# A change to a kernel

A Trainium2 kernel in raw Bass. Each change is traced through the code before it is run; then its result is given, and at the end why.

## The inputs

The reference program's inputs, by name, type and shape:

~~~text
x: float32 [3125, 64]
src: int32 [103125]
dst: int32 [103125]
edge_attr_16: float32 [103125, 16]
edge_attr_64: float32 [103125, 64]
edge_attr_9: float32 [103125, 9]
L0_gnn_W_in: float32 [64, 128]
L0_gnn_b_in: float32 [128]
L0_gnn_eW1: float32 [4, 256, 64]
L0_gnn_eb1: float32 [4, 64]
L0_gnn_eW2: float32 [4, 64, 64]
L0_gnn_eb2: float32 [4, 64]
L0_gnn_nW1: float32 [4, 192, 128]
L0_gnn_nb1: float32 [4, 128]
L0_gnn_nW2: float32 [4, 128, 128]
L0_gnn_nb2: float32 [4, 128]
L0_gnn_W_out: float32 [128, 64]
L0_gnn_b_out: float32 [64]
L1_gnn_Wq: float32 [64, 128]
L1_gnn_Cqk: float32 [64, 9, 128]
L1_gnn_Cv: float32 [64, 9, 128]
L1_gnn_k_w1: float32 [64, 64]
L1_gnn_k_b1: float32 [64]
L1_gnn_k_w2: float32 [64, 128]
L1_gnn_k_b2: float32 [128]
L1_gnn_v_w1: float32 [64, 64]
L1_gnn_v_b1: float32 [64]
L1_gnn_v_w2: float32 [64, 128]
L1_gnn_v_b2: float32 [128]
L1_gnn_W_out: float32 [128, 64]
L1_gnn_W_self: float32 [64, 64]
L1_gnn_gamma: float32 [64]
L1_gnn_beta: float32 [64]
L2_gnn_W1: float32 [144, 64]
L2_gnn_b1: float32 [64]
L2_gnn_W2: float32 [64, 64]
L2_gnn_b2: float32 [64]
L2_gnn_W3: float32 [128, 64]
L2_gnn_b3: float32 [64]
~~~

## The kernel

This version passes the check below. Parts that the changes do not touch are left out, as marked.

~~~python
from contextlib import ExitStack
import concourse.bass as bass
from concourse import mybir
ALU = mybir.AluOpType
ACT = mybir.ActivationFunctionType
AX = mybir.AxisListType
F32 = mybir.dt.float32
BF16 = mybir.dt.bfloat16
I32 = mybir.dt.int32
P = 128
N = 3125
NE = 103125
# ... lines 13 to 25 left out
GT = 4
GE = GT * P
PER = {"s": 1, "d": 1}
TILES = {o: groups(PER[o]) * PER[o] for o in "sd"}
# ... lines 30 to 34 left out
CH = 5
CHN = CH * P
HALF = CHN // 2
NCH = NB // CH
BIG = 1.0e30
NOKEY = 255
A, S = 16, 9
H, HD = 8, 16
# ... lines 43 to 45 left out
FD = F_NODE + 1
WD = OKV + FD
CHUNK = -(-TILES["d"] // (2 * (LAYERS - 1) * GT)) * GT
# ... lines 49 to 56 left out
KQ = 16
MQ = TILES["d"] // KQ
LQ = MQ * P
assert MQ * KQ == TILES["d"] and KQ * H == P
class Signal:
    def __init__(self, nc, ctx, name):
        self.sem = ctx.enter_context(nc.semaphore("s_" + name))
        self.n = 0
    def at(self, ins, by=1):
        self.n += by
        ins.then_inc(self.sem, by)
class Turn:
    def __init__(self, n, unroll, t, j, fixed):
        self.n, self.u, self.t, self.j, self.fixed = n, unroll, t, j, fixed
# ... lines 71 to 94 left out
def build(nc, x_in, src_in, dst_in, ea16, ea64, ea9, L0_W_in, L0_b_in, L0_eW1, L0_eb1, L0_eW2, L0_eb2, L0_nW1,
# ... lines 96 to 98 left out
    with ExitStack() as ctx:
        signals = {}
        def sig(name):
            if name not in signals:
                signals[name] = Signal(nc, ctx, name)
            return signals[name]
        def sb(name, shape, dt=F32):
            return ctx.enter_context(nc.sbuf_tensor(name, shape, dt))
        def dram(name, shape, dt=F32):
            return nc.dram_tensor(name, shape, dt, kind="Internal").ap()
        PS = ctx.enter_context(nc.psum_tensor("psum", [P, 8 * 512], F32))
        bank = [PS[:, b * 512:(b + 1) * 512] for b in range(8)]
        pe, dve, act, pool, sp = nc.tensor, nc.vector, nc.scalar, nc.gpsimd, nc.sync
        done = sig("dve_step")
        loaded = sig("loaded")
# ... lines 114 to 118 left out
        def step(ins):
            done.at(ins)
            dve.wait_ge(done.sem, done.n)
# ... lines 122 to 125 left out
        def halves(lo):
            return PS[:, lo * 512:(lo + 2) * 512].rearrange("p (k n) -> p k n", k=2)[:, :, 0:HALF]
        ident = sb("ident", [P, P])
        lane = sb("lane", [P, 1])
        node_iota = sb("node_iota", [P, P])
        ones = sb("ones", [P, P])
# ... lines 132 to 141 stand in the diff
        iota_done = sig("iota")
        def constants_pool():
            iota_done.at(pool.iota(node_iota[:], [[1, P]], base=0, channel_multiplier=0, allow_small_or_imprecise_dtypes=True))
            iota_done.at(pool.iota(lane[:], [[0, 1]], base=0, channel_multiplier=1, allow_small_or_imprecise_dtypes=True))
        def constants_dve():
            dve.memset(ones[:], 1.0)
            dve.memset(onesb[:], 1.0)
            dve.wait_ge(iota_done.sem, iota_done.n)
            step(dve.tensor_scalar(ident[:], node_iota[:], lane[:, 0:1], None, ALU.is_equal))
            patterns.at(dve.tensor_scalar(table[:, :, F_OTHER], table[:, :, F_OTHER], lane[:, 0:1], float(NB), ALU.add, ALU.mult))
            dve.tensor_scalar(before[:], node_iota[:], lane[:, 0:1], None, ALU.is_gt)
            dve.tensor_scalar(real[:], lane[:], float(N - (NB - 1) * P), None, ALU.is_lt)
            dve.tensor_copy(is_part[:], ident[0:3, 0:3])
# ... lines 155 to 158 left out
        def split_bias(row3, parts3, work):
            hi, mid, low, left = work
# ... lines 161 to 201 left out
        def tmp(name, shape, dt=F32):
            return pre.enter_context(nc.sbuf_tensor(name, shape, dt))
# ... lines 204 to 232 left out
        gb = tmp("gb", [P, 7])
# ... lines 234 to 245 left out
        sorting = ctx.enter_context(ExitStack())
        def ts(name, shape, dt=F32):
            return sorting.enter_context(nc.sbuf_tensor(name, shape, dt))
# ... lines 249 to 256 left out
        tied = ts("tied", [P, W, P], BF16)
        iota_ps, earlier = bank[2][:, 0:P], bank[2][:, P:2 * P]
        chosen = ts("chosen", [P, W, NB])
# ... lines 260 to 265 stand in the diff
            emptied.at(dve.memset(src[:], NB * P))
            emptied.at(dve.memset(dst[:], NB * P))
# ... lines 268 to 273 stand in the diff
        def edges_sp():
            sp.wait_ge(emptied.sem, 2)
            sp.nop(nofuse=True)
            for t_, in_, there in ((src, src_in, src_in_done), (dst, dst_in, dst_in_done)):
# ... lines 278 to 285 stand in the diff
            act.wait_ge(dst_in_done.sem, dst_in_done.n)
            act.nop(nofuse=True)
            weights_in.at(act.dma_start(kvw1[:, 0:D], L1_k_w1), 16)
# ... lines 289 to 309 left out
        totals, gb_done, gb_rows, rec_set, row_set = sig("totals"), sig("gb"), sig("gb_rows"), sig("rec_set"), sig("row_set")
# ... lines 311 to 315 left out
        def offsets_pe():
            pe.wait_ge(done.sem, done.n)
            pe.matmul(bank[4][:, 0:NB], ones[:], cnt[:], start=True, stop=True)
            totals.at(pe.matmul(bank[5][:, 0:NB], before[:], cnt[:], start=True, stop=True))
        def offsets_dve(o):
            size, GC = PER[o] * P, -(-TILES[o] // (PER[o] * P))
            dve.wait_ge(totals.sem, totals.n)
# ... lines 323 to 355 left out
        def ranks_s_pe(cols, at):
            n_ = cols.stop - cols.start
            for b in range(NB):
                pe.wait_ge(done.sem, places_ready[b])
# ... lines 360 to 394 left out
        def ends_sp(at):
            sp.wait_ge(done.sem, at)
            sp.wait_ge(filled_d.sem, filled_d.n)
            sp.nop(nofuse=True)
            for b in range(0, NB, CH):
                last = nc.values_load_multi_w_load_instructions(
# ... lines 401 to 430 left out
        def digits_of(k, s_):
# ... lines 432 to 434 left out
            dve.tensor_tensor(oh_lo[j][:], iota_ps.unsqueeze(1).broadcast_to([P, W, P]),
                              lo8[:, bass.ds(i * W, W)].unsqueeze(2).broadcast_to([P, W, P]), ALU.is_equal).then_inc(digits.sem, 1)
# ... lines 437 to 448 left out
        def rows_pe():
            pe.wait_ge(done.sem, done.n)
# ... lines 451 to 479 left out
        def totals_pe():
            pe.wait_ge(done.sem, done.n)
# ... lines 482 to 513 left out
        def places_pe():
            pe.wait_ge(done.sem, done.n)
# ... lines 516 to 539 left out
        def places_act():
            def turn(k):
                if k.live(1):
# ... lines 543 to 546 left out
                    act.copy(snap[j][:], bank[4][:, 0:(W + 1) * NB]).then_inc(snapped.sem, 1)
            turns(act, NT8, 2, 5, turn)
        def places_dve():
            def turn(k):
                if k.live(2):
# ... lines 552 to 555 left out
                    dve.tensor_tensor(chosen[:], bank[5][:, 0:W * NB].rearrange("p (t b) -> p t b", b=NB), oh_hi[j][:], ALU.mult).then_inc(picked.sem, 1)
# ... lines 557 to 621 left out
        copied, turned, evicted, product, stored = sig("copied"), sig("turned"), sig("evicted"), sig("product"), sig("stored")
# ... lines 623 to 735 left out
        def h_pe():
            for i in range(NCH):
                if i:
                    pe.wait_ge(evicted.sem, evicted.n + i)
# ... lines 740 to 742 left out
        def h_act():
            for i in range(NCH):
                act.wait_ge(product.sem, product.n + i + 1)
                act.activation(hT[:, i * CHN:(i + 1) * CHN].rearrange("p (k n) -> p k n", k=2), halves(0), ACT.Identity,
                               bias=b_in[:, 0:1]).then_inc(evicted.sem, 1)
# ... lines 748 to 767 left out
        def scatter_s_pool():
# ... lines 769 to 772 left out
            for c in range(EC):
# ... lines 774 to 783 left out
                scattered[j].at(pool.indirect_dma_start(
                    slots["s"], bass.IndirectOffsetOnAxis(ap=row["s"][:, c:c + 1], axis=0), rec_s[:, c, :], None,
                    bounds_check=TILES["s"] * P - 1, oob_is_err=False, engine_sem=described.sem), 16)
# ... lines 787 to 834 left out
        whole, left = TILES["s"] // P, TILES["s"] % P
        table_in, keys_turned, keys_copied, keys_out = sig("table_in"), sig("keys_turned"), sig("keys_copied"), sig("keys_out")
# ... lines 837 to 841 left out
        def table_s_dve():
            dve.wait_ge(table_in.sem, table_in.n)
            dve.tensor_copy(gidx["s"][:], table[:, :, F_OTHER])
            step(dve.tensor_copy(key["s"][:], table[:, :, F_KEY]))
        def keys_pe(o, at):
            pe.wait_ge(done.sem, at)
# ... lines 848 to 869 left out
        def factor_pe():
            pe.wait_ge(done.sem, biases_split)
# ... lines 872 to 903 left out
        def factor_act():
# ... lines 905 to 907 left out
            def turn(k):
# ... lines 909 to 921 left out
                if k.live(5):
# ... lines 923 to 927 left out
                    act.copy(eo[j][:, :, 0:OKV], PS[:, lo * 512:lo * 512 + EW * OKV].rearrange("p (t f) -> p t f", f=OKV)).then_inc(e_out.sem, 1)
# ... lines 929 to 934 left out
                if k.live(3):
# ... lines 936 to 939 left out
                    act.copy(einT[j][:], bank[0][0:D, 0:EW * P]).then_inc(e_turnT.sem, 1)
# ... lines 941 to 970 left out
        oht = sb("oht", [P, W * P])
# ... lines 972 to 974 left out
        def net_buffers(of):
            stack = ctx.enter_context(ExitStack())
            def nb(name, shape, dt=F32):
                return stack.enter_context(nc.sbuf_tensor(f"{name}_{of}", shape, dt))
# ... lines 979 to 983 left out
        chunk = [chunks.enter_context(nc.sbuf_tensor(f"chunk{j}", [P, CHUNK, FD], F32)) for j in range(2)]
        turnedc = [chunks.enter_context(nc.sbuf_tensor(f"turnedc{j}", [GT * FD, CHUNK // GT * P], F32)) for j in range(2)]
        qst_b = chunks.enter_context(nc.sbuf_tensor("qst_b", [P, CH, D], F32))
        def edge_messages(o, local, feature=None, opening={}):
            n, per = TILES[o] // W, PER[o]
# ... lines 989 to 996 left out
            def messages_sp():
                def turn(k):
                    if k.live(0):
                        i, j = k.i(0), k.buf(0)
                        if k.has(0, 2):
                            sp.wait_ge(oht_set.sem, oht_set.n + i - 1)
                            sp.nop(nofuse=True)
# ... lines 1004 to 1009 stand in the diff
                                sp.nop(nofuse=True)
                            sp.dma_start(fe[j][:], slot_rows[:, bass.ds(i * (W * FD), W * FD)]).then_inc(feat_in[j].sem, 16)
                turns(sp, n, depth, lead, turn, AHEAD)
# ... lines 1013 to 1079 left out
            def messages_act():
                def turn(k):
# ... lines 1082 to 1089 left out
                    if feature and k.live(3):
# ... lines 1091 to 1094 left out
                        act.copy(feT[:], bank[4][0:4 * FD, 0:2 * P]).then_inc(fe_kept.sem, 1)
# ... lines 1096 to 1098 left out
                        if k.has(4, 2):
                            act.wait_ge(summed.sem, summed.n + i - 1)
                        act.activation(msg[j][:], bank[2][:, :], ACT.Silu).then_inc(silu2.sem, 1)
# ... lines 1102 to 1107 stand in the diff
                            dve.wait_ge(rows_in[j].sem, rows_in[j].n + (k.uses(0, AHEAD) - 1) * (16 * W))
                        dve.tensor_copy(gi[j][:], gidx[o][:, bass.ds(i * W, W)]).then_inc(gi_set.sem, 1)
                    if k.live(3):
# ... lines 1111 to 1114 left out
                        dve.tensor_scalar(oht[:], kr[j][:], lane[:, 0:1], None, ALU.is_equal).then_inc(oht_set.sem, 1)
                    if k.live(5):
# ... lines 1117 to 1119 left out
                        dve.tensor_tensor(
                            ohs[j][:], node_iota[:].unsqueeze(1).broadcast_to([P, W, P]),
                            key[o][:, bass.ds(i * W, W)].unsqueeze(2).broadcast_to([P, W, P]), ALU.is_equal).then_inc(oh_set.sem, 1)
# ... lines 1123 to 1171 left out
        def blocks_of(eng, o, i, tiles=W):
            ng = tiles // PER[o]
            return nc.values_load_multi_w_load_instructions(
                blk[o][0:1, bass.ds(i * ng, ng)], engines=[eng.engine], min_val=0, max_val=NB - 1,
                skip_runtime_bounds_check_because="each counts those of the NB - 1 inner block ends that lie at or before its group")[1]
        def gather_p(i):
            bl = blocks_of(pe, "s", i)
            for t in range(W):
                ins = pe.matmul(bank[0][:, t * D:(t + 1) * D], oht[:, t * P:(t + 1) * P],
                                ptab[:, bass.ds(bl[t // PER["s"]] * D, D)], start=True, stop=True)
            return ins
# ... lines 1183 to 1188 stand in the diff
                if l:
                    features_out_sp(l)
# ... lines 1191 to 1196 stand in the diff
            def sums_first():
                step(dve.memset(aggT[:], 0.0))
            def chunk_first():
                chunk_dve(l)
                chunk_pe(l)
# ... lines 1202 to 1209 stand in the diff
            z_silu, z2_done, h_set, formed, p_kept, summed_up = (sig(x) for x in ("z_silu", "z2", "h_set", "formed", "p_kept", "x_added"))
            out_ps = bank[6][:, 0:CH * D].rearrange("p (b f) -> p b f", f=D)
            next_ps = PS[:, 6 * 512:6 * 512 + CHN].rearrange("p (b k f) -> p b k f", b=CH, k=2)
            def stage_pe():
# ... lines 1214 to 1217 left out
                def first_of_two(i):
                    if i >= 2:
                        pe.wait_ge(z_silu.sem, z_silu.n + i - 1)
                    for k in range(2):
                        s_ = slice(i * CHN + k * HALF, i * CHN + (k + 1) * HALF)
                        to = bank[2 * (i % 2) + k][:, 0:HALF]
                        pe.matmul(to, m1a[:], hT[:, s_], start=True, stop=False)
                        ins = pe.matmul(to, m1b[:], aggT[:, s_], start=False, stop=True)
# ... lines 1226 to 1234 left out
                def products(i):
# ... lines 1236 to 1238 left out
                    elif i:
                        pe.wait_ge(p_kept.sem, p_kept.n + i)
                        pe.wait_ge(evicted.sem, evicted.n + i)
# ... lines 1242 to 1258 left out
            def stage_act():
                act.wait_ge(m_in.sem, m_in.n)
                def silu(i):
# ... lines 1262 to 1264 left out
                    of = PS[:, 2 * (i % 2) * 512:(2 * (i % 2) + 2) * 512].rearrange("p (k n) -> p k n", k=2)[:, :, 0:HALF]
                    act.activation(z1s[i % 2][:].rearrange("p (k n) -> p k n", k=2), of, ACT.Silu, bias=c1[:, 0:1]).then_inc(z_silu.sem, 1)
                def evict(i):
# ... lines 1268 to 1270 left out
                    act.copy(qsts[i % 2][:], next_ps[:, :, 1, :]).then_inc(evicted.sem, 1)
# ... lines 1272 to 1280 left out
            def stage_dve():
# ... lines 1282 to 1285 left out
                def h(i):
                    dve.wait_ge(z2_done.sem, z2_done.n + i + 1)
                    s_ = hT[:, i * CHN:(i + 1) * CHN].rearrange("p (k n) -> p k n", k=2)
                    dve.scalar_tensor_tensor(s_, halves(4), c2[:, 0:1], s_, ALU.add, ALU.add).then_inc(h_set.sem, 1)
                def keep(i):
                    dve.wait_ge(formed.sem, formed.n + i + 1)
                    dve.tensor_tensor(ptab[:, i * CH * D:(i + 1) * CH * D].rearrange("p (b f) -> p b f", f=D), next_ps[:, :, 0, :],
                                      b1[:].unsqueeze(1).broadcast_to([P, CH, D]), ALU.add).then_inc(p_kept.sem, 1)
                def add(i):
                    dve.wait_ge(formed.sem, formed.n + i + 1)
                    s_ = xn[:, i * CH:(i + 1) * CH, :]
                    dve.tensor_tensor(s_, s_, out_ps, ALU.add).then_inc(summed_up.sem, 1)
# ... lines 1298 to 1306 left out
            def stage_sp():
# ... lines 1308 to 1310 left out
                for i in range(NCH):
                    sp.wait_ge(evicted.sem, evicted.n + i + 1)
# ... lines 1313 to 1333 left out
        features_out = sig("features_out")
# ... lines 1335 to 1372 left out
        def chunk_act(l):
            turned = chunk_turned.n - len(list(chunk_banks(l)))
            act.wait_ge(features_out.sem, features_out.n)
            for m, h, g0, ng in chunk_banks(l):
                act.wait_ge(chunk_turned.sem, turned + m + 1)
                chunk_kept.at(act.copy(turnedc[h][:, g0 * P:(g0 + ng) * P], bank[4 + m % 4][0:GT * FD, 0:ng * P]))
        def features_out_sp(l):
            sp.wait_ge(chunk_kept.sem, chunk_kept.n)
            sp.nop(nofuse=True)
            for h in range(2):
                t0, w = chunk_part(l, h)
                to = shT[:, t0 * P:(t0 + w) * P].rearrange("s (g t e) -> s t g e", t=GT, e=P)
                rows_out.at(sp.dma_start(slot_rows[:, t0 * FD:(t0 + w) * FD], chunk[h][:, 0:w, :].rearrange("p t r -> p (t r)")), 16)
                to_n = nodeT[1 + t0 * P:1 + (t0 + w) * P].rearrange("(a g t e) -> a t g e", a=1, t=GT, e=P)
                for t in range(GT):
                    features_out.at(sp.dma_start(to_n[:, t, :, :], turnedc[h][t * FD + F_NODE:t * FD + F_NODE + 1, 0:w // GT * P].rearrange("s (g e) -> s g e", e=P)), 16)
                    features_out.at(sp.dma_start(to[:, t, :, :], turnedc[h][t * FD + F_SH:t * FD + F_SH + S, 0:w // GT * P].rearrange("s (g e) -> s g e", e=P)), 16)
        def scatters_end():
            for j in range(AHEAD):
                sp.wait_ge(e_gone[j].sem, e_gone[j].n)
            sp.nop(nofuse=True)
# ... lines 1394 to 1399 stand in the diff
        ctx1 = ctx.enter_context(ExitStack())
        def t1(name, shape, dt=F32):
            return ctx1.enter_context(nc.sbuf_tensor(name, shape, dt))
        wq = t1("wq", [D, H * HD])
        cw = t1("cw", [P, KC + 1, OKV])
        wo1 = t1("wo1", [P, D])
        wself = t1("wself", [D, D])
# ... lines 1407 to 1413 stand in the diff
            for half, C in enumerate((L1_Cqk, L1_Cv)):
                o = slice(half * 128, (half + 1) * 128)
                for s in range(S - 1):
                    act.dma_start(cw[s % SQ * DQ:(s % SQ + 1) * DQ, s // SQ * 2:s // SQ * 2 + 2, o],
                                  C[:, s, :].rearrange("(h d) o -> d h o", d=DQ)).then_inc(loaded.sem, 16)
                act.dma_start(cw[0:D, KC, o], C[:, S - 1, :]).then_inc(loaded.sem, 16)
            loaded.n += 16 * (1 + 2 * S)
        def weights1_sp():
            loaded.at(sp.dma_start(wo1[:], L1_W_out), 16)
# ... lines 1423 to 1438 stand in the diff
            for k in range(4):
                loaded.at(sp.dma_start(w1e[k // 2][k * FD + F_ATTR:k * FD + F_ATTR + A, k % 2 * D:(k % 2 + 1) * D], L2_W1[2 * D:2 * D + A, :]), 16)
            loaded.at(sp.dma_start(b1[:], rows(L2_b1)), 16)
            for k in range(2):
                loaded.at(sp.dma_start(w2[k * D:(k + 1) * D, k * D:(k + 1) * D], L2_W2), 16)
            loaded.at(sp.dma_start(b2r[:], L2_b2.partition_broadcast(3)), 16)
            loaded.at(sp.dma_start(w3a, L2_W3[0:D, :]), 16)
            loaded.at(sp.dma_start(w3b, L2_W3[D:2 * D, :]), 16)
            loaded.at(sp.dma_start(b3[:], rows(L2_b3)), 16)
# ... lines 1448 to 1450 left out
        keys_pe("d", done.n)
# ... lines 1452 to 1456 left out
        sp.wait_ge(loaded.sem, loaded.n)
        sp.wait_ge(features_out.sem, features_out.n)
        sp.wait_ge(rows_out.sem, rows_out.n)
        sp.nop(nofuse=True)
# ... lines 1461 to 1468 left out
        def q_pe():
            for m in range(NY):
# ... lines 1471 to 1478 left out
                if m % 2 and i < NCH:
                    if i >= 2:
                        pe.wait_ge(evicted.sem, evicted.n + i - 1)
# ... lines 1482 to 1486 left out
        def q_act():
            for i in range(NCH):
                act.wait_ge(product.sem, product.n + i + 1)
                at = i % 2 * 1024
                act.copy(qtab[:, i * CHN:(i + 1) * CHN], PS[:, at:at + CHN]).then_inc(evicted.sem, 1)
# ... lines 1492 to 1520 left out
        def t2(name, shape, dt=F32):
            return loop1.enter_context(nc.sbuf_tensor(name, shape, dt))
# ... lines 1523 to 1546 left out
        def logits_sp():
            def turn(k):
                if k.live(0):
# ... lines 1550 to 1555 left out
                    for s_ in range(S - 1):
                        sp.dma_start(shb[j][s_ % SQ * DQ:(s_ % SQ + 1) * DQ, s_ // SQ, :],
                                     shT[s_:s_ + 1, bass.ds(i * GE, GE)].rearrange("a n -> (a n)").partition_broadcast(DQ)).then_inc(feat_in1[j].sem, 16)
# ... lines 1559 to 1610 left out
        def logits_act():
            def turn(k):
                if k.live(4):
# ... lines 1614 to 1617 left out
                    act.dma_start(vtab[:, bass.ds(i * (GT * H * HD), GT * H * HD)].rearrange("p (t f) -> p t f", f=H * HD),
                                  kv[j][:, :, H * HD:OKV]).then_inc(v_out[j].sem, 16)
# ... lines 1620 to 1625 left out
                if k.live(4):
# ... lines 1627 to 1629 left out
                    act.copy(attall[:, bass.ds(i * (GT * H), GT * H)], att[j][:]).then_inc(s1["att_kept"].sem, 1)
# ... lines 1631 to 1639 left out
        def logits_dve():
            def factors(k, p, s):
                if k.live(s):
# ... lines 1643 to 1652 left out
                    dve.tensor_tensor(kv[j][:, 2 * p:2 * p + 2, :], gx2[r][:, 2 * p:2 * p + 2, D:XW], wkv[j][:, 2 * p:2 * p + 2, 0:OKV], ALU.mult).then_inc(s1[f"kv{p}"].sem, 1)
# ... lines 1654 to 1666 left out
            def turn(k):
# ... lines 1668 to 1674 left out
                if k.live(4):
# ... lines 1676 to 1680 left out
                    dve.tensor_tensor(qk[:], kv[j][:, :, 0:H * HD], bank[4][:, :].rearrange("p (t f) -> p t f", t=GT), ALU.mult).then_inc(s1["qk_set"].sem, 1)
                    upto(dve, "qk_set", k, 4)
                    upto(dve, "att_kept", k, 4, 2)
                    dve.tensor_reduce(att[j][:], qk[:].rearrange("p t (h d) -> p (t h) d", d=HD), AX.X, ALU.add).then_inc(s1["att_set"].sem, 1)
# ... lines 1685 to 1717 left out
        join()
        loop1.close()
        loop3 = ExitStack()
# ... lines 1721 to 1835 stand in the diff
        dve.memset(acc[:], 0.0)
        dve.memset(acc_odd[:], 0.0)
        loop2 = ExitStack()
        def t3(name, shape, dt=F32):
            return loop2.enter_context(nc.sbuf_tensor(name, shape, dt))
        v_in = [t3(f"v_in{j}", [P, W, H * HD]) for j in range(AHEAD)]
# ... lines 1842 to 1846 left out
        G2 = TILES["d"] // W
# ... lines 1848 to 1855 left out
        def sums_sp():
            def turn(k):
                if k.live(0):
# ... lines 1859 to 1861 left out
                    sp.dma_start(v_in[r][:].rearrange("p t f -> p (t f)"), vtab[:, bass.ds(i * (W * H * HD), W * H * HD)]).then_inc(v_here[r].sem, 16)
# ... lines 1863 to 1877 left out
        def sums_act():
            def turn(k):
                if k.live(1):
# ... lines 1881 to 1883 left out
                    act.copy(msg1[j][:, :, 0:H * (HD + 1)].rearrange("p t (h d) -> p t h d", h=H)[:, :, :, HD],
                             attall[:, bass.ds(i * (W * H), W * H)].rearrange("p (t h) -> p t h", h=H)).then_inc(s1["exs"].sem, 1)
            turns(act, G2, depth2, lead2, turn, AHEAD)
        def sums_pool():
            def turn(k):
                if k.live(1):
# ... lines 1890 to 1892 left out
                    pool.tensor_tensor(
# ... lines 1894 to 1896 left out
                        ALU.mult).then_inc(s1["msg_set"].sem, 1)
            turns(pool, G2, depth2, lead2, turn, AHEAD)
        def sums_dve():
            def turn(k):
                if k.live(1):
                    i, j = k.i(1), k.buf(1)
                    upto(dve, "summed1", k, 1, 2)
                    dve.tensor_tensor(
                        ohs2[j][:], node_iota[:].unsqueeze(1).broadcast_to([P, W, P]),
                        key["d"][:, bass.ds(i * W, W)].unsqueeze(2).broadcast_to([P, W, P]), ALU.is_equal).then_inc(s1["oh1_set"].sem, 1)
# ... lines 1907 to 1934 left out
        def update1_dve():
            step(dve.tensor_tensor(acc[:], acc[:], acc_odd[:], ALU.add))
            dve.tensor_copy(deg[:], av[:, :, AW - 1])
            for i in range(NCH):
# ... lines 1939 to 1941 left out
                if i:
                    dve.wait_ge(turned.sem, turned.n + i)
# ... lines 1944 to 1953 left out
        def update1_pe():
            for i in range(NCH):
                pe.wait_ge(upd_set.sem, upd_set.n + i + 1)
                if i:
                    pe.wait_ge(evicted.sem, evicted.n + i)
# ... lines 1959 to 1961 left out
                ins.then_inc(turned.sem, 1)
                pe.wait_ge(evicted.sem, evicted.n + i + 1)
# ... lines 1964 to 1970 left out
        def update1_act():
            for i in range(NCH):
                act.wait_ge(turned.sem, turned.n + i + 1)
                if i:
                    act.wait_ge(product.sem, product.n + i)
                act.copy(updT[:], PS[:, 0:CHN]).then_inc(evicted.sem, 1)
# ... lines 1977 to 1984 left out
        across = [P, NB, D]
        by_f = "p b f -> p f b"
        all_summed = sig("all_summed")
        step(dve.tensor_reduce(part[:], att_o[:].rearrange(by_f), AX.X, ALU.add))
        pe.wait_ge(done.sem, done.n)
        all_summed.at(pe.matmul(bank[0][:, 0:D], ones[:], part[:], start=True, stop=True))
        dve.wait_ge(all_summed.sem, all_summed.n)
# ... lines 1992 to 1996 left out
        pe.wait_ge(done.sem, done.n)
        all_summed.at(pe.matmul(bank[1][:, 0:D], ones[:], part[:], start=True, stop=True))
        dve.wait_ge(all_summed.sem, all_summed.n)
# ... lines 2000 to 2043 left out
        def update2_dve():
            def bias(i):
                dve.wait_ge(product.sem, product.n + i + 1)
                dve.tensor_tensor(qs[i % 2][:], bank[i % 2][:, 0:CH * D].rearrange("p (b f) -> p b f", f=D),
                                  b3[:].unsqueeze(1).broadcast_to([P, CH, D]), ALU.add).then_inc(biased.sem, 1)
            def add(i):
                dve.wait_ge(silu_done.sem, silu_done.n + i + 1)
                s_ = xn[:, i * CH:(i + 1) * CH, :]
# ... lines 2052 to 2057 left out
        def update2_pe():
            for i in range(NCH):
                if i >= 2:
                    pe.wait_ge(biased.sem, biased.n + i - 1)
                for b in range(CH):
                    o, mine = bank[i % 2][:, b * D:(b + 1) * D], slice(i * CHN + b * P, i * CHN + (b + 1) * P)
# ... lines 2064 to 2079 left out
        sp.wait_ge(done.sem, done.n)
        sp.nop(nofuse=True)
        loaded.at(sp.dma_start(xr.rearrange("(b p) f -> p b f", p=P), sq[:]), 16)
        sp.wait_ge(loaded.sem, loaded.n)
        sp.nop(nofuse=True)
# ... lines 2085 to 2163 left out
        sp.nop(nofuse=True)
# ... lines 2165 to 2185 left out
~~~

## The check

Each version is built for the chip and then run in the instruction-level simulator with its race detector on. The run must end, and the outputs must be finite and agree with the reference within bounds. A version can fail by a data race, a semaphore race, a deadlock, NaN or inf, wrong values, a read of memory that it has not written, or a refusal by the build. The simulator fills memory that was never written with NaN and refuses most reads of bytes that still belong to an earlier tile.

## Change 1, to the kernel above

~~~diff
--- before.py
+++ after.py
@@ -132,10 +132,14 @@
         before = sb("before", [P, P])
         real = sb("real", [P, 1])
         onesb = sb("onesb", [3, P], BF16)
+        no_node = sb("no_node", [1, 1])
+        linkrow = sb("linkrow", [1, P + 1])
+        keeprow = sb("keeprow", [1, 2 * P])
         is_part = sb("is_part", [3, 3])
         vtab = dram("vtab", [P, TILES["d"] * H * HD])
         shT = dram("shT", [S, TILES["d"] * P])
         nodeT = dram("nodeT", [1 + TILES["d"] * P])
+        cutrow = dram("cutrow", [3, KQ * LQ], BF16)
         lorow = dram("lorow", [EC8 * P], BF16)
         noderow = dram("noderow", [EC8 * P])
         xr2 = dram("xr2", [NPAD, XW])
@@ -260,6 +264,7 @@
         nrank = ts("nrank", [P, W])
         emptied, weights_in, filled_s, filled_d = sig("emptied"), sig("weights_in"), sig("filled_s"), sig("filled_d")
         patterns, x_in_done, src_in_done, dst_in_done = sig("patterns"), sig("x_in"), sig("src_in"), sig("dst_in")
+        first_node = sig("first_node")
         wide_rows = slots["d"].rearrange("(p t) r -> p t r", p=P)
         slot_rows = dram("slot_rows", [P, TILES["d"] * FD])
         def edges_dve():
@@ -268,6 +273,7 @@
             dve.memset(onesw[:], 1.0)
             emptied.at(dve.memset(kvw2[:], 0.0))
             emptied.at(dve.memset(xn[:], 0.0))
+            emptied.at(dve.memset(no_node[:], -2.0))
             dve.memset(w2[:], 0.0)
             step(dve.memset(table[:], 0.0))
             patterns.at(dve.memset(table[:, :, F_KEY], float(NOKEY)))
@@ -278,8 +284,10 @@
                 for p0, p1 in WHOLE:
                     there.at(sp.dma_start(t_[p0:p1, :], in_[p0 * EC:p1 * EC].rearrange("(p c) -> p c", c=EC)), 16)
                 there.at(sp.dma_start(t_[P - 1:P, 0:ETAIL], in_[(P - 1) * EC:NE].rearrange("(a c) -> a c", a=1)), 16)
+            sp.wait_ge(emptied.sem, emptied.n)
             sp.wait_ge(patterns.sem, patterns.n)
             sp.nop(nofuse=True)
+            first_node.at(sp.dma_start(nodeT[0:1].rearrange("(a b) -> a b", a=1), no_node[:]), 16)
             filled_s.at(sp.dma_start(slots["s"].rearrange("(p t) r -> p (t r)", p=P), table[:].rearrange("p t r -> p (t r)")), 16)
         def edges_act():
             act.wait_ge(emptied.sem, emptied.n)
@@ -1004,6 +1012,10 @@
                         sp.dma_start(kr[j][:], keyrow[o][bass.ds(i * (W * P), W * P)].partition_broadcast(P)).then_inc(keys_in[j].sem, 16)
                         if k.fixed and k.t == 2 and "sp" in opening:
                             opening["sp"]()
+                        if k.fixed and k.t == 5 and "nodes" in opening:
+                            opening["nodes"]()
+                        if k.fixed and k.t == 7 and "later" in opening:
+                            opening["later"]()
                         if feature:
                             if k.has(0, 2):
                                 sp.wait_ge(fe_turned.sem, fe_turned.n + i - 1)
@@ -1102,6 +1114,8 @@
                 turns(act, n, depth, lead, turn, AHEAD)
             def messages_dve():
                 def turn(k):
+                    if k.fixed and k.t == 6 and "dve" in opening:
+                        opening["dve"]()
                     if k.live(0):
                         i, j = k.i(0), k.buf(0, AHEAD)
                         if k.has(0, AHEAD):
@@ -1183,6 +1197,48 @@
         qsts = [qst, qst_b]
         z1s = [z1T, hcur]
         kept_in = [sig(f"kept_in{j}") for j in range(2)]
+        PC = LQ // H
+        assert PC * P == KQ * LQ
+        cuts = ctx.enter_context(ExitStack())
+        nodes2 = cuts.enter_context(nc.sbuf_tensor("nodes2", [P, PC + 1], F32))
+        edges2 = cuts.enter_context(nc.sbuf_tensor("edges2", [P, 2], F32))
+        edgerow = cuts.enter_context(nc.sbuf_tensor("edgerow", [1, 3, KQ], F32))
+        cut3 = cuts.enter_context(nc.sbuf_tensor("cut3", [P, 3, PC], BF16))
+        cut_in, cut_set, cut_out, link_set = sig("cut_in"), sig("cut_set"), sig("cut_out"), sig("link_set")
+        def cuts_in_sp():
+            sp.wait_ge(features_out.sem, features_out.n)
+            sp.wait_ge(first_node.sem, first_node.n)
+            sp.nop(nofuse=True)
+            by_sub = nodeT[1:1 + KQ * LQ].rearrange("(p n) -> p n", n=PC)
+            cut_in.at(sp.dma_start(nodes2[:, 1:PC + 1], by_sub), 16)
+            cut_in.at(sp.dma_start(nodes2[:, 0:1], nodeT[0:KQ * LQ].rearrange("(p n) -> p n", n=PC)[:, 0:1], allow_slow_non_contiguous=True), 16)
+            of_first = nodeT[1:1 + KQ * LQ].rearrange("(k n) -> k n", n=LQ)[:, 0:1]
+            of_last = nodeT[1:1 + KQ * LQ].rearrange("(k n) -> k n", n=LQ)[:, LQ - 1:LQ]
+            of_prev = nodeT[0:KQ * LQ].rearrange("(k n) -> k n", n=LQ)[:, 0:1]
+            for x, of in enumerate((of_first, of_last)):
+                cut_in.at(sp.dma_start(edges2[:, x:x + 1], of.broadcast_to([KQ, H]).unsqueeze(2), allow_slow_non_contiguous=True), 16)
+            for x, of in enumerate((of_first, of_last, of_prev)):
+                cut_in.at(sp.dma_start(edgerow[:, x, :], of.rearrange("k a -> a k"), allow_slow_non_contiguous=True), 16)
+        def cuts_dve_early():
+            dve.wait_ge(cut_in.sem, cut_in.n)
+            for x in range(2):
+                cut_set.at(dve.tensor_scalar(cut3[:, 1 + x, :], nodes2[:, 1:PC + 1], edges2[:, x:x + 1], -BIG, ALU.not_equal, ALU.mult))
+            link_set.at(dve.tensor_tensor(nodes2[:, 0:PC], nodes2[:, 1:PC + 1], nodes2[:, 0:PC], ALU.not_equal))
+            link_set.at(dve.memset(linkrow[:, P:P + 1], -BIG))
+            link_set.at(dve.tensor_tensor(edgerow[:, 2, :], edgerow[:, 0, :], edgerow[:, 2, :], ALU.not_equal))
+            link_set.at(dve.tensor_tensor(edgerow[:, 1, :], edgerow[:, 0, :], edgerow[:, 1, :], ALU.not_equal))
+            dve.wait_ge(link_set.sem, link_set.n)
+            cut_set.at(dve.tensor_scalar(cut3[:, 0, :], nodes2[:, 0:PC], -BIG, None, ALU.mult))
+            by_head = [row_.rearrange("a (h k) -> a h k", h=H) for row_ in (linkrow[:, 0:P], linkrow[:, 1:P + 1], keeprow[:, 0:P], keeprow[:, P:2 * P])]
+            whole_row = edgerow[:, 1, :].unsqueeze(1).broadcast_to([1, H, KQ])
+            step(dve.tensor_scalar(by_head[0], edgerow[:, 2, :].unsqueeze(1).broadcast_to([1, H, KQ]), -BIG, None, ALU.mult))
+            step(dve.scalar_tensor_tensor(by_head[2], whole_row, -BIG, by_head[0], ALU.mult, ALU.add))
+            step(dve.scalar_tensor_tensor(by_head[3], whole_row, -BIG, by_head[1], ALU.mult, ALU.add))
+        def cuts_out_sp():
+            sp.wait_ge(cut_set.sem, cut_set.n)
+            sp.nop(nofuse=True)
+            for x in range(3):
+                cut_out.at(sp.dma_start(cutrow[x:x + 1, :].rearrange("a (p n) -> p (a n)", p=P), cut3[:, x, :]), 16)
         def layer(l):
             last = l + 1 == LAYERS
             def while_edges_sp():
@@ -1191,6 +1247,10 @@
                     node_weights_sp(l)
                 if not last:
                     product_weights_sp(l + 1)
+            def while_edges_dve():
+                cuts_dve_early()
+            def then_sp():
+                cuts_out_sp()
             def while_edges_act():
                 if not last:
                     chunk_in_act(l + 1)
@@ -1202,8 +1262,10 @@
                 chunk_act(l)
                 pe.wait_ge(chunk_kept.sem, chunk_kept.n)
                 pe.nop(nofuse=True)
-            edge_messages("s", gather_p, opening={"sp": while_edges_sp, "chunk": chunk_first if l else sums_first,
-                                                  "act": while_edges_act})
+            opening = {"sp": while_edges_sp, "chunk": chunk_first if l else sums_first, "act": while_edges_act}
+            if last:
+                opening.update(nodes=cuts_in_sp, dve=while_edges_dve, later=then_sp)
+            edge_messages("s", gather_p, opening=opening)
             node_stage(l, last)
         def node_stage(l, last):
             added = sig("added")
@@ -1394,6 +1456,7 @@
         scatters_end()
         for l in range(LAYERS):
             layer(l)
+        cuts.close()
         chunks.close()
         net.close()
         deg = sb("deg", [P, NB])
@@ -1407,7 +1470,6 @@
         gamma, beta = qst[:, 0, :], qst[:, 1, :]
         qtab = hT
         attall = t1("attall", [P, TILES["d"] * H])
-        no_node = t1("no_node", [1, 1])
         xcc = ptab[0:D, 0:CHN]
         def weights1_act():
             act.dma_start(wq[:], L1_Wq).then_inc(loaded.sem, 16)
@@ -1423,16 +1485,12 @@
             loaded.at(sp.dma_start(wself[:], L1_W_self), 16)
             loaded.at(sp.dma_start(gamma[:], rows(L1_gamma)), 16)
             loaded.at(sp.dma_start(beta[:], rows(L1_beta)), 16)
-            sp.wait_ge(done.sem, done.n)
-            sp.nop(nofuse=True)
-            loaded.at(sp.dma_start(nodeT[0:1].rearrange("(a b) -> a b", a=1), no_node[:]), 16)
         def x_rows_sp():
             loaded.at(sp.dma_start(xr2[:, 0:D].rearrange("(b p) f -> p b f", p=P), xn[:]), 16)
         w1n, w1e = w1[0:D], (m2[0:4 * FD, :], m1a[0:4 * FD, :])
         w3a, w3b, b3 = w_in[:, 0:D], w_in[:, D:2 * D], b_out
         for half in w1e:
-            dve.memset(half, 0.0)
-        step(dve.memset(no_node[:], -2.0))
+            step(dve.memset(half, 0.0))
         def weights2_sp():
             loaded.at(sp.dma_start(w1n[:, 1, :], L2_W1[0:D, :]), 16)
             loaded.at(sp.dma_start(w1n[:, 0, :], L2_W1[D:2 * D, :]), 16)
@@ -1721,115 +1779,130 @@
         def t4(name, shape, dt=F32):
             return loop3.enter_context(nc.sbuf_tensor(name, shape, dt))
         lrow = t4("lrow", [P, LQ])
-        run = t4("run", [P, LQ + 1])
-        cut = t4("cut", [P, LQ + 1])
-        ends = t4("ends", [P, 3])
-        erow = oht[0:1, 0:3 * P].rearrange("p (x h k) -> p x h k", x=3, h=H)
-        crow = oht[0:1, 3 * P:4 * P].rearrange("p (h k) -> p h k", h=H)
-        ctmp = t4("ctmp", [1, H])
-        carry = t4("carry", [P, 1])
-        nodes_in, rows_turned1, rows_kept1, ends_turned = sig("table_in"), sig("turned"), sig("evicted"), sig("all_summed")
-        carry_there, back_turned, less_set, ex_set = sig("totals"), sig("gb"), sig("less"), sig("exp")
+        cut = t4("cut", [P, LQ + 1], BF16)
+        with_first, with_last = t4("with_first", [P, LQ], BF16), t4("with_last", [P, LQ], BF16)
+        ends = t4("ends", [P, 2])
+        erow = t4("erow", [1, 2 * P])
+        srow = t4("srow", [1, P])
+        crow = t4("crow", [1, 2 * P])
+        carry = t4("carry", [P, 2])
+        reordered, reordered_act = sig("reordered"), sig("reordered_act")
+        cut_here = [sig(f"cut_here{x}") for x in range(3)]
+        rows_turned1, rows_kept1, ends_turned = sig("turned"), sig("evicted"), sig("all_summed")
+        carry_there, row_maxed, back_turned, less_set, ex_set = sig("totals"), sig("row_maxed"), sig("gb"), sig("less"), sig("exp")
         by_tile = attall[:].rearrange("p (k m h) -> p m h k", k=KQ, m=MQ)
-        def nodes_sp():
-            for h in range(H):
-                mine = slice(h * KQ, (h + 1) * KQ)
-                nodes_in.at(sp.dma_start(run[mine, 1:LQ + 1], nodeT[1:1 + KQ * LQ].rearrange("(k n) -> k n", n=LQ)), 16)
-                nodes_in.at(sp.dma_start(run[mine, 0:1], nodeT[0:KQ * LQ].rearrange("(k n) -> k n", n=LQ)[:, 0:1], allow_slow_non_contiguous=True), 16)
-        def rows1_dve():
-            step(dve.tensor_copy(cut[:, 0:LQ].rearrange("p (m h k) -> p m h k", m=MQ, h=H), by_tile))
+        QB = MQ // 4
+        parts = [(q, min(q + 4, QB)) for q in range(0, QB, 4)]
+        half_q = QB // 2
+        assert QB * 4 == MQ
+        def cuts_sp():
+            sp.wait_ge(cut_out.sem, cut_out.n)
+            sp.nop(nofuse=True)
+            for x, to in enumerate((cut[:, 0:LQ], with_first[:], with_last[:])):
+                for h in range(H):
+                    cut_here[x].at(sp.dma_start(to[h * KQ:(h + 1) * KQ, :], cutrow[x:x + 1, :].rearrange("a (k n) -> k (a n)", n=LQ)), 16)
+        def reorder(copy, m0, m1):
+            return copy(lrow[:, m0 * P:m1 * P].rearrange("p (m h k) -> p m h k", h=H, k=KQ), by_tile[:, m0:m1, :, :])
         def rows1_pe():
-            pe.wait_ge(done.sem, done.n)
-            pe.nop(nofuse=True)
-            for q in range(MQ // 4):
+            for q in range(QB):
+                if q == 0:
+                    pe.wait_ge(reordered.sem, reordered.n)
+                if q == half_q:
+                    pe.wait_ge(reordered_act.sem, reordered_act.n)
                 if q >= 4:
                     pe.wait_ge(rows_kept1.sem, rows_kept1.n + q - 3)
-                    pe.nop(nofuse=True)
+                pe.nop(nofuse=True)
                 for m in range(4):
-                    ins = pe.transpose(bank[q % 4][:, m * P:(m + 1) * P], cut[:, (q * 4 + m) * P:(q * 4 + m + 1) * P], ident[:])
+                    ins = pe.transpose(bank[q % 4][:, m * P:(m + 1) * P], lrow[:, (q * 4 + m) * P:(q * 4 + m + 1) * P], ident[:])
                 ins.then_inc(rows_turned1.sem, 1)
         def rows1_act():
-            for q in range(MQ // 4):
+            for q in range(QB):
                 act.wait_ge(rows_turned1.sem, rows_turned1.n + q + 1)
                 act.copy(lrow[:, q * 4 * P:(q + 1) * 4 * P], bank[q % 4][:, :]).then_inc(rows_kept1.sem, 1)
-        def cuts_dve():
-            dve.wait_ge(nodes_in.sem, nodes_in.n)
-            dve.wait_ge(rows_turned1.sem, rows_turned1.n + MQ // 4)
-            step(dve.tensor_tensor(cut[:, 0:LQ], run[:, 1:LQ + 1], run[:, 0:LQ], ALU.not_equal))
-            dve.memset(cut[:, LQ:LQ + 1], 0.0)
-            step(dve.tensor_scalar(cut[:, 0:LQ], cut[:, 0:LQ], -BIG, None, ALU.mult))
-            dve.tensor_copy(ends[:, 1:2], cut[:, 0:1])
-            step(dve.tensor_reduce(ends[:, 2:3], cut[:, 1:LQ], AX.X, ALU.min))
-            step(dve.memset(carry[:], -BIG))
-        def forward():
-            step(dve.tensor_tensor_scan(run[:, 0:LQ], cut[:, 0:LQ], lrow[:], carry[:, 0:1], ALU.add, ALU.max))
-        def backward():
-            step(dve.tensor_tensor_scan(lrow[:, ::-1], cut[:, 1:LQ + 1][:, ::-1], run[:, 0:LQ][:, ::-1], carry[:, 0:1], ALU.add, ALU.max))
-        def across(order):
-            pe.wait_ge(done.sem, done.n)
+        def within_rows_dve():
+            mid = half_q * 4 * P
+            step(dve.memset(cut[:, LQ:LQ + 1], 0.0))
+            dve.wait_ge(cut_here[0].sem, cut_here[0].n)
+            dve.wait_ge(rows_kept1.sem, rows_kept1.n + half_q)
+            step(dve.tensor_tensor_scan(lrow[:, 0:mid], cut[:, 0:mid], lrow[:, 0:mid], -BIG, ALU.add, ALU.max))
+            dve.wait_ge(rows_kept1.sem, rows_kept1.n + QB)
+            step(dve.tensor_tensor_scan(lrow[:, mid:LQ], cut[:, mid:LQ], lrow[:, mid:LQ], lrow[:, mid - 1:mid], ALU.add, ALU.max))
+            step(dve.tensor_copy(ends[:, 0:1], lrow[:, LQ - 1:LQ]))
+            step(dve.tensor_tensor_scan(lrow[:, ::-1], cut[:, 1:LQ + 1][:, ::-1], lrow[:, ::-1], -BIG, ALU.add, ALU.max))
+            row_maxed.at(dve.tensor_copy(ends[:, 1:2], lrow[:, 0:1]))
+        def ends_pe():
+            pe.wait_ge(row_maxed.sem, row_maxed.n)
             pe.nop(nofuse=True)
-            for x in range(3):
+            for x in range(2):
                 ins = pe.matmul(PS[0:1, 4 * 512 + x * P:4 * 512 + (x + 1) * P], ends[:, x:x + 1], ident[:], start=True, stop=True)
             ends_turned.at(ins)
+        def across_dve():
+            dve.memset(crow[:], -BIG)
             dve.wait_ge(ends_turned.sem, ends_turned.n)
-            dve.memset(crow[:], -BIG)
-            step(dve.tensor_copy(oht[0:1, 0:3 * P], PS[0:1, 4 * 512:4 * 512 + 3 * P]))
-            for k in range(1, KQ):
-                to, of = (k, k - 1) if order > 0 else (KQ - 1 - k, KQ - k)
-                linked = to if order > 0 else of
-                step(dve.tensor_tensor(ctmp[:], crow[:, :, of], erow[:, 2, :, of], ALU.add))
-                step(dve.tensor_tensor(ctmp[:], ctmp[:], erow[:, 0, :, of], ALU.max))
-                step(dve.tensor_tensor(crow[:, :, to], ctmp[:], erow[:, 1, :, linked], ALU.add))
-            pe.wait_ge(done.sem, done.n)
+            step(dve.tensor_copy(erow[:], PS[0:1, 4 * 512:4 * 512 + 2 * P]))
+            step(dve.tensor_tensor_scan(srow[:], keeprow[:, 0:P], erow[:, 0:P], -BIG, ALU.add, ALU.max))
+            step(dve.tensor_tensor(crow[:, 1:P], srow[:, 0:P - 1], linkrow[:, 1:P], ALU.add))
+            step(dve.tensor_tensor_scan(srow[:, ::-1], keeprow[:, P:2 * P][:, ::-1], erow[:, P:2 * P][:, ::-1], -BIG, ALU.add, ALU.max))
+            row_maxed.at(dve.tensor_tensor(crow[:, P:2 * P - 1], srow[:, 1:P], linkrow[:, 1:P], ALU.add))
+        def across_pe():
+            pe.wait_ge(row_maxed.sem, row_maxed.n)
             pe.nop(nofuse=True)
-            carry_there.at(pe.matmul(bank[5][:, 0:1], oht[0:1, 3 * P:4 * P], ones[0:1, 0:1], start=True, stop=True))
+            for x in range(2):
+                ins = pe.matmul(bank[5][:, x:x + 1], crow[:, x * P:(x + 1) * P], ones[0:1, 0:1], start=True, stop=True)
+            carry_there.at(ins)
+        def carries_dve():
             dve.wait_ge(carry_there.sem, carry_there.n)
-            step(dve.tensor_copy(carry[:], bank[5][:, 0:1]))
-        def back1_pe():
-            pe.wait_ge(done.sem, done.n)
-            pe.nop(nofuse=True)
-            for q in range(MQ // 4):
+            step(dve.tensor_copy(carry[:], bank[5][:, 0:2]))
+            for x in (1, 2):
+                dve.wait_ge(cut_here[x].sem, cut_here[x].n)
+            def whole(c):
+                s_ = slice(parts[c][0] * 4 * P, parts[c][1] * 4 * P)
+                step(dve.scalar_tensor_tensor(lrow[:, s_], with_first[:, s_], carry[:, 0:1], lrow[:, s_], ALU.add, ALU.max))
+                row_maxed.at(dve.scalar_tensor_tensor(lrow[:, s_], with_last[:, s_], carry[:, 1:2], lrow[:, s_], ALU.add, ALU.max))
+            def less(c):
+                for q in range(*parts[c]):
+                    dve.wait_ge(back_turned.sem, back_turned.n + q + 1)
+                    a = by_tile[:, q * 4:(q + 1) * 4, :, :]
+                    dve.tensor_tensor(a, a, bank[q % 4][:, :].rearrange("p (m h k) -> p m h k", m=4, k=KQ), ALU.subtract).then_inc(less_set.sem, 1)
+            for c in range(len(parts)):
+                whole(c)
+                if c:
+                    less(c - 1)
+            less(len(parts) - 1)
+        def back1_pe(corrected):
+            for q in range(QB):
+                if q % 4 == 0:
+                    pe.wait_ge(row_maxed.sem, corrected + q // 4 + 1)
                 if q >= 4:
                     pe.wait_ge(less_set.sem, less_set.n + q - 3)
-                    pe.nop(nofuse=True)
+                pe.nop(nofuse=True)
                 for m in range(4):
                     ins = pe.transpose(bank[q % 4][:, m * P:(m + 1) * P], lrow[:, (q * 4 + m) * P:(q * 4 + m + 1) * P], ident[:])
                 ins.then_inc(back_turned.sem, 1)
-        def back1_dve():
-            for q in range(MQ // 4):
-                dve.wait_ge(back_turned.sem, back_turned.n + q + 1)
-                for m in range(4):
-                    a = by_tile[:, q * 4 + m, :, :]
-                    ins = dve.tensor_tensor(a, a, bank[q % 4][:, m * P:(m + 1) * P].rearrange("p (h k) -> p h k", k=KQ), ALU.subtract)
-                ins.then_inc(less_set.sem, 1)
         def exp_act():
-            act.wait_ge(less_set.sem, less_set.n + MQ // 4)
-            for c in range(4):
-                part_ = attall[:, c * TILES["d"] * H // 4:(c + 1) * TILES["d"] * H // 4]
+            by_row = attall[:].rearrange("p (k n) -> p k n", k=KQ)
+            for q0, q1 in parts:
+                act.wait_ge(less_set.sem, less_set.n + q1)
+                part_ = by_row[:, :, q0 * 4 * H:q1 * 4 * H]
                 act.activation(part_, part_, ACT.Exp).then_inc(ex_set.sem, 1)
-        nodes_sp()
-        rows1_dve()
+        cuts_sp()
+        reordered.at(reorder(dve.tensor_copy, 0, half_q * 4))
+        reordered_act.at(reorder(act.copy, half_q * 4, MQ))
         dve.wait_ge(loaded.sem, loaded.n)
         rows1_pe()
         rows1_act()
         split_bias(b2r[:], b2[:], b2w)
-        cuts_dve()
-        dve.wait_ge(rows_kept1.sem, rows_kept1.n + MQ // 4)
-        forward()
-        step(dve.tensor_copy(ends[:, 0:1], run[:, LQ - 1:LQ]))
-        across(1)
-        forward()
-        step(dve.memset(carry[:], -BIG))
-        backward()
-        step(dve.tensor_copy(ends[:, 0:1], lrow[:, 0:1]))
-        across(-1)
-        backward()
-        back1_pe()
-        back1_dve()
+        within_rows_dve()
+        ends_pe()
+        across_dve()
+        across_pe()
+        corrected = row_maxed.n
+        carries_dve()
+        back1_pe(corrected)
         exp_act()
         for x in (rows_turned1, rows_kept1, back_turned, less_set):
-            x.n += MQ // 4
-        ex_set.n += 4
+            x.n += QB
+        ex_set.n += len(parts)
         join()
         loop3.close()
         acc, acc_odd = t1("acc", [P, NB * AW]), t1("acc_odd", [P, NB * AW])
~~~

### Trace

1. The diff, hunk by hunk.
   - Constants: SBUF `no_node`, `linkrow` [1, 129], `keeprow` [1, 256]; DRAM `cutrow` [3, KQ*LQ] bf16.
   - `edges_dve`: signal `first_node`, and a memset of `no_node` that adds to `emptied`.
   - `edges_sp`: a wait on `emptied.n`, then a DMA of `no_node` to `nodeT[0:1]`.
   - `messages_sp`: hook "nodes" at `k.t == 5` and hook "later" at `k.t == 7`.
   - `messages_dve`: hook "dve" at `k.t == 6`, at the top of `turn`.
   - Before `layer`: `nodes2`, `edges2`, `edgerow`, `cut3`, four signals and three functions.
   - `layer`: the last layer's opening gains the three hooks.
   - After the layers: `cuts.close()`; the old `no_node`, its DMA and its wait on `done` go; the `w1e` memsets become steps.
   - Scan section: rewritten with `cut`, `with_first`, `with_last`, `ends`, `erow`, `srow`, `crow`, `carry`, banks 0 to 5 and signals `reordered`, `reordered_act`, `cut_here`, `row_maxed`.

2. `no_node`: `emptied.at(dve.memset(no_node[:], -2.0))` writes it, and SP reads it after `sp.wait_ge(emptied.sem, emptied.n)`. The printed increments are src, dst, `kvw2`, `xn` and `no_node`, so five. `edges_act` already takes `emptied.n` in the same way, so the count includes them if `edges_dve` is built first. The older `sp.wait_ge(emptied.sem, 2)` still means the src and dst memsets if those are the first two; the order of calls between lines 266 and 273 supports that, since `kvw2` comes after. The element is written once, and `cuts_in_sp` waits on `first_node`.

3. Are the slot features complete when "nodes" reads `nodeT`? `features_out_sp(l)` is issued on SP at t = 2 of the same pass, ahead of t = 5. With two chunks for each of the LAYERS-1 later layers, `CHUNK` covers TILES["d"], and `cuts_in_sp` waits for `features_out.n` first. The data are there. DMAs complete without SP's help, so this wait alone ends.

4. Where does SP stand when it reaches the "nodes" hook? Inside `if k.live(0)` the order is: `if k.has(0, 2): sp.wait_ge(oht_set.sem, oht_set.n + i - 1)`, `sp.nop`, the `kr[j]` DMA, then the hooks. `kr` has two buffers, and the wait protects the reuse of item i-2's buffer.
   - t = 0, 1: no wait.
   - t = 2: wait for base + 1, item 0's `oht`.
   - t = 5: wait for base + 4, the `oht` of items 0, 1, 2 and 3.
   - t = 7: wait for base + 6, items 0 to 5.

   So `cuts_in_sp` is reached only once item 3's `oht` exists.

5. When does DVE make item 3's `oht`? It is under `if k.live(3)`: `dve.tensor_scalar(oht[:], kr[j][:], ... ).then_inc(oht_set.sem, 1)`. Stage s of a turn handles item t - s, as the stage numbering of `live` and `i` implies (the body of `Turn` is left out). Item 0 falls in DVE turn 3, item 2 in turn 5 and item 3 in turn 6.
   The new hook is the first statement of `turn`: `if k.fixed and k.t == 6 and "dve" in opening: opening["dve"]()`. It runs `cuts_dve_early`, whose first instruction is `dve.wait_ge(cut_in.sem, cut_in.n)`. On DVE queue order the hook therefore precedes item 3's `oht`, which is further down the same turn.

6. Does the wait have a real value? `cut_in.at` is called 2 + 2 + 3 = 7 times, each by 16, so `cut_in.n` is 112 if `messages_sp` is built before `messages_dve`. The calls of the two are left out; `messages_sp` is defined first, and the DVE wait makes sense only in that order. With 112:
   - DVE in turn 6 waits for `cut_in` = 112 with `oht_set` at base + 3.
   - SP at t = 5 waits for `oht_set` = base + 4 before it issues any `cut_in` DMA.

   Each waits for the other. Can another engine raise `oht_set` or `cut_in`? The printed increments are only those two sources. Can DVE step past its wait? Its queue is strict FIFO in the Trainium skill's PSUM account, so the later `oht` cannot overtake. The cycle is closed and does not depend on timing.

7. What if DVE is built first? Then `cut_in.n` is 0, the wait passes at once, and DVE reads `nodes2` and `edges2` before the DMAs have written them, a read of memory that it has not written. SP at t = 5 then passes after DVE turn 6, so the reads even come before the writes. That order fails as well, under another letter.

8. `cuts_out_sp` is built in the same pass over SP's turns as `cuts_in_sp`, so with SP first `cut_set.n` is still 0 there and its wait is empty. Is `cut3` then raced? At t = 7 SP has waited for base + 6, item 5's `oht` in DVE turn 8, behind the writes of turn 6. The DVE queue order behind that count would cover it, so this is not the first fault.

9. Operands in the early cuts: the second `tensor_scalar` op uses one pointer scalar and an immediate; `nodes2[:, 0:PC]` is overwritten in place one element behind its shifted input. An ascending `tensor_tensor` has no 2-port mode, so the read at n+1 precedes the write at n+1. `link_set` is waited for before its results are read. Nothing here is met before step 6.

10. The scan section, briefly. `rows1_pe` waits for `reordered`, then for `reordered_act` at `half_q`; `row_maxed` increments twice in each `whole` pair, plus others. `back1_pe` asks for `corrected + q // 4 + 1`: for q = 0 that is `corrected` + 1, and each `whole(c)` adds one through its single `row_maxed.at`, its first op being a `step`. `corrected` is taken after `across_dve`, so the count fits. `whole(c)` precedes `less(c - 1)` on DVE, and PE for part c needs `less_set` only up to q - 3, which is in `less(c - 1)`. That ordering ends.

11. Weighing: the certain fault is the cycle of step 6, met in the last layer's source-edge pass, before any of the scan code. It rests on item t - s at stage s and on SP's turns being built before DVE's; the reverse build order would give a read of unwritten memory instead. The forecast is a hang between SP at t = 5 and DVE at turn 6, with `oht_set` at base + 3 and `cut_in` at 0.

Verdict before the run: it deadlocks (chance of passing: 7 in 100).

### Result

The version deadlocked.

~~~text
DeadlockException: Deadlock detected!
simulate(): machine quiescent with 15 timeline(s) still parked — deadlock:
  Core 0: DVE waits for SP, SP waits for DVE.
  The program has branches, so an instruction said to be still to come may never run.
  Core 0: DVE is stuck at I-32287 (TensorScalarPtr, kernel.py:1225): s_cut_in (Sem172) is 0 and must be >= 112. SP I-29721 (DMACopy, kernel.py:1213) would ad
~~~

## Trying a fix

Step 6 found it: DVE is stuck with `s_cut_in` at 0 of 112, and line 1213, a `cut_in` DMA, lies behind SP's `oht_set` wait at t = 5. Hook "nodes" needs an earlier turn. The 112 proves SP is built first, so step 8's `cut_set` wait is empty as written; the patch also gives it its three increments.

~~~diff
--- before.py
+++ after.py
@@ -1013,5 +1013,5 @@
                         if k.fixed and k.t == 2 and "sp" in opening:
                             opening["sp"]()
-                        if k.fixed and k.t == 5 and "nodes" in opening:
+                        if k.fixed and k.t == 4 and "nodes" in opening:
                             opening["nodes"]()
                         if k.fixed and k.t == 7 and "later" in opening:
@@ -1236,5 +1236,5 @@
             step(dve.scalar_tensor_tensor(by_head[3], whole_row, -BIG, by_head[1], ALU.mult, ALU.add))
         def cuts_out_sp():
-            sp.wait_ge(cut_set.sem, cut_set.n)
+            sp.wait_ge(cut_set.sem, cut_set.n + 3)
             sp.nop(nofuse=True)
             for x in range(3):
~~~

At t = 4 SP waits only for base + 3, item 2's `oht` of DVE turn 5, so all seven DMAs are issued before DVE's wait in turn 6 can block them. The `cut_set` total is 2 + 1 = 3, reached before SP's t = 7. The remaining risk is a hidden fault in the scan section, or in reuse of `cut3` after `cuts.close()` before `cut_out` is awaited. A pass is likelier than not. Chance of passing: 80 in 100.

The patched version passed the check.

The run confirms that moving "nodes" to t = 4 ends the cycle, and it shows no second fault in the scan section or in the reuse of `cut3`; the patched version was not run on a chip. It cures the fault and keeps every part of the change. The `+ 3` makes explicit an order that, as step 8 reads it, SP's `oht_set` wait at t = 7 already gave through DVE's queue. No run tested that hunk alone, so it is not proven to be needed.

## Why change 1 failed

The deciding rule comes from the code: a wait placed in a software pipeline must not precede, on its own queue, an increment that its producer waits for before it produces what the wait needs. Before the change the printed lines of this pass held no DVE wait on a DMA that SP issued behind a later one-hot wait; SP ran behind DVE's one-hots without DVE needing anything from that later turn. A chip would hang too: the waits are the program's own, and the Trainium skill's PSUM page makes VectorE's queue strict FIFO.

The trace in hindsight. The verdict before the run was right. Steps 4 to 6 decided it. The required count settles step 6's open condition that SP's turns are built before DVE's, so step 7's other build order did not occur.

Step 10 is false where it says "`row_maxed` increments twice in each `whole` pair": each `whole(c)` has one `row_maxed.at`, so one increment, as the same step's later count uses.

Step 5 took the stage-to-item mapping from a `Turn` body that is left out; the reported cycle and the pass at t = 4 agree with it. Step 8 leaned on DVE queue order to cover `cut3`. The failing run never got that far, and the patched version waits for the three `cut_set` increments, so neither run tests the empty wait.

To carry over. When a change places a producer and a consumer hook at fixed turns of a software pipeline, work out which item each engine has finished at that turn, and check that no wait ahead of the producer's work, such as an existing buffer-reuse wait, needs an increment queued behind the consumer's new wait.
